# A change to a kernel

A Trainium2 kernel in raw Bass. Each change is traced through the code before it is run; then its result is given, and at the end why.

## The reference

~~~python
import numpy as np
import jax
import jax.numpy as jnp
def _softmax(x, axis=-1):
    return jax.nn.softmax(x, axis=axis)
def _gelu(x):
    return jax.nn.gelu(x, approximate=True)
def _silu(x):
    return jax.nn.silu(x)
def _sigmoid(x):
    return jax.nn.sigmoid(x)
def _layernorm(x, axis=-1, eps=1e-05):
    m = jnp.mean(x, axis=axis, keepdims=True)
    v = jnp.var(x, axis=axis, keepdims=True)
    return (x - m) / jnp.sqrt(v + eps)
def _scatter_add(tgt, idx, src, axis=0):
    return tgt.at[idx].add(src)
def _segment_sum(src, seg, n):
    return jax.ops.segment_sum(src, seg, n)
kernel_name = 'mk_macaron_d1_jaxref_r4_28c420'
def setup_inputs(seed: int=0):
    np.random.seed(seed)
    _w = jnp.asarray
    def _L0_attn_setup():
        import jax, jax.numpy as jnp
        import numpy as np
        EMB = 256
        HEADS = 16
        HEADSIZE = EMB // HEADS
        EPS = 1e-05
        def _layernorm(x, g, b):
            m = jnp.mean(x, axis=-1, keepdims=True)
            v = jnp.mean((x - m) ** 2, axis=-1, keepdims=True)
            return (x - m) * jax.lax.rsqrt(v + EPS) * g + b
        key = jax.random.key(seed)
        ks = jax.random.split(key, 6)
        B, T = (4, 512)
        s = 1.0 / np.sqrt(EMB)
        return {'x': jax.random.normal(ks[0], (B, T, EMB), dtype=jnp.float32), 'Wk': jax.random.normal(ks[1], (EMB, EMB), dtype=jnp.float32) * s, 'Wq': jax.random.normal(ks[2], (EMB, EMB), dtype=jnp.float32) * s, 'Wv': jax.random.normal(ks[3], (EMB, EMB), dtype=jnp.float32) * s, 'Wo': jax.random.normal(ks[4], (EMB, EMB), dtype=jnp.float32) * s, 'bo': jnp.zeros((EMB,), dtype=jnp.float32), 'kln_g': jnp.ones((HEADSIZE,), dtype=jnp.float32), 'kln_b': jnp.zeros((HEADSIZE,), dtype=jnp.float32), 'qln_g': jnp.ones((HEADSIZE,), dtype=jnp.float32), 'qln_b': jnp.zeros((HEADSIZE,), dtype=jnp.float32)}
    _L0_attn_in = _L0_attn_setup()
    def _L0_ffn_setup():
        import jax, jax.numpy as jnp
        import numpy as np
        B, S, D = (8, 1024, 256)
        E, R, K = (6, 16, 2)
        key = jax.random.key(seed)
        ks = jax.random.split(key, 9)
        sc = 0.02
        return {'x': jax.random.normal(ks[0], (B, S, D), jnp.float32), 'base_W': jax.random.normal(ks[1], (D, D), jnp.float32) * sc, 'base_b': jax.random.normal(ks[2], (D,), jnp.float32) * sc, 'shared_A': jax.random.normal(ks[3], (R, D), jnp.float32) * sc, 'shared_B': jax.random.normal(ks[4], (D, R), jnp.float32) * sc, 'routed_A': jax.random.normal(ks[5], (E, R, D), jnp.float32) * sc, 'routed_B': jax.random.normal(ks[6], (E, D, R), jnp.float32) * sc, 'router_W': jax.random.normal(ks[7], (E, D), jnp.float32) * sc, 'router_b': jax.random.normal(ks[8], (E,), jnp.float32) * sc}
    _L0_ffn_in = _L0_ffn_setup()
    _d = {'L0_attn_x': _L0_attn_in['x'], 'L0_attn_Wk': _L0_attn_in['Wk'], 'L0_attn_Wq': _L0_attn_in['Wq'], 'L0_attn_Wv': _L0_attn_in['Wv'], 'L0_attn_Wo': _L0_attn_in['Wo'], 'L0_attn_bo': _L0_attn_in['bo'], 'L0_attn_kln_g': _L0_attn_in['kln_g'], 'L0_attn_kln_b': _L0_attn_in['kln_b'], 'L0_attn_qln_g': _L0_attn_in['qln_g'], 'L0_attn_qln_b': _L0_attn_in['qln_b'], 'L0_ffn_base_W': _L0_ffn_in['base_W'], 'L0_ffn_base_b': _L0_ffn_in['base_b'], 'L0_ffn_shared_A': _L0_ffn_in['shared_A'], 'L0_ffn_shared_B': _L0_ffn_in['shared_B'], 'L0_ffn_routed_A': _L0_ffn_in['routed_A'], 'L0_ffn_routed_B': _L0_ffn_in['routed_B'], 'L0_ffn_router_W': _L0_ffn_in['router_W'], 'L0_ffn_router_b': _L0_ffn_in['router_b']}
    _x0 = _d['L0_attn_x']
    _d['L0_attn_x'] = jax.random.normal(jax.random.fold_in(jax.random.key(seed), 1), (1, 4096, 256), dtype=_x0.dtype)
    del _x0
    return _d
def reference(L0_attn_x, L0_attn_Wk, L0_attn_Wq, L0_attn_Wv, L0_attn_Wo, L0_attn_bo, L0_attn_kln_g, L0_attn_kln_b, L0_attn_qln_g, L0_attn_qln_b, L0_ffn_base_W, L0_ffn_base_b, L0_ffn_shared_A, L0_ffn_shared_B, L0_ffn_routed_A, L0_ffn_routed_B, L0_ffn_router_W, L0_ffn_router_b):
    def _L0_attn_ref(x, Wk, Wq, Wv, Wo, bo, kln_g, kln_b, qln_g, qln_b):
        import jax, jax.numpy as jnp
        import numpy as np
        EMB = 256
        HEADS = 16
        HEADSIZE = EMB // HEADS
        EPS = 1e-05
        def _layernorm(x, g, b):
            m = jnp.mean(x, axis=-1, keepdims=True)
            v = jnp.mean((x - m) ** 2, axis=-1, keepdims=True)
            return (x - m) * jax.lax.rsqrt(v + EPS) * g + b
        B, T, E = x.shape
        k = jnp.einsum('bte,fe->btf', x, Wk).reshape(B, T, HEADS, HEADSIZE)
        q = jnp.einsum('bte,fe->btf', x, Wq).reshape(B, T, HEADS, HEADSIZE)
        v = jnp.einsum('bte,fe->btf', x, Wv).reshape(B, T, HEADS, HEADSIZE)
        k = _layernorm(k, kln_g, kln_b)
        q = _layernorm(q, qln_g, qln_b)
        scale = E ** (-0.25)
        q = q * scale
        k = k * scale
        dot = jnp.einsum('bihd,bjhd->bhij', q, k)
        causal = jnp.triu(jnp.ones((T, T), dtype=bool), k=1)
        dot = jnp.where(causal, -jnp.inf, dot)
        att = jax.nn.softmax(dot, axis=-1)
        out = jnp.einsum('bhij,bjhd->bihd', att, v).reshape(B, T, E)
        return jnp.einsum('bte,fe->btf', out, Wo) + bo
    def _L0_ffn_ref(x, base_W, base_b, shared_A, shared_B, routed_A, routed_B, router_W, router_b):
        import jax, jax.numpy as jnp
        import numpy as np
        B, S, D = (8, 1024, 256)
        E, R, K = (6, 16, 2)
        base_out = jax.lax.stop_gradient(jnp.einsum('bsi,oi->bso', x, base_W) + base_b)
        shared_out = jnp.einsum('bsr,or->bso', jnp.einsum('bsi,ri->bsr', x, shared_A), shared_B)
        logits = jnp.einsum('bsi,ei->bse', x, router_W) + router_b
        gate = jax.nn.softmax(logits, axis=-1)
        topk_w, topk_i = jax.lax.top_k(gate, K)
        sparse_w = jnp.sum(jax.nn.one_hot(topk_i, E, dtype=gate.dtype) * topk_w[..., None], axis=-2)
        sparse_w = sparse_w / (jnp.sum(sparse_w, axis=-1, keepdims=True) + 1e-06)
        h = jnp.einsum('bsi,eri->bser', x, routed_A)
        routed_outs = jnp.einsum('bser,eor->bseo', h, routed_B)
        routed_out = jnp.einsum('bseo,bse->bso', routed_outs, sparse_w)
        return base_out + shared_out + routed_out
    x = L0_attn_x
    x = x + 0.5 * _L0_ffn_ref(_layernorm(x, axis=-1), L0_ffn_base_W, L0_ffn_base_b, L0_ffn_shared_A, L0_ffn_shared_B, L0_ffn_routed_A, L0_ffn_routed_B, L0_ffn_router_W, L0_ffn_router_b)
    x = x + _L0_attn_ref(_layernorm(x, axis=-1), L0_attn_Wk, L0_attn_Wq, L0_attn_Wv, L0_attn_Wo, L0_attn_bo, L0_attn_kln_g, L0_attn_kln_b, L0_attn_qln_g, L0_attn_qln_b)
    x = x + 0.5 * _L0_ffn_ref(_layernorm(x, axis=-1), L0_ffn_base_W, L0_ffn_base_b, L0_ffn_shared_A, L0_ffn_shared_B, L0_ffn_routed_A, L0_ffn_routed_B, L0_ffn_router_W, L0_ffn_router_b)
    return x
_drawn_inputs = setup_inputs
def setup_inputs(seed=0):
    import zlib
    import numpy as np
    out = dict(_drawn_inputs(seed))
    spreads = {'L0_attn_bo': (0.0, 0.1),
     'L0_attn_kln_g': (1.0, 0.6),
     'L0_attn_kln_b': (0.0, 2.0),
     'L0_attn_qln_g': (1.0, 0.6),
     'L0_attn_qln_b': (0.0, 2.0)}
    factors = {'L0_attn_Wk': 2.803,
     'L0_attn_Wq': 2.767,
     'L0_ffn_routed_A': 3.387,
     'L0_ffn_routed_B': 3.393,
     'L0_ffn_router_W': 4.249,
     'L0_ffn_router_b': 8.0}
    for name, (base, spread) in spreads.items():
        noise = np.random.default_rng([zlib.crc32(name.encode()), seed]).standard_normal(out[name].shape)
        drawn = base * np.exp(spread * noise) if base else spread * noise
        out[name] = jnp.asarray(drawn.astype(out[name].dtype))
    for name, factor in factors.items():
        out[name] = (out[name] * factor).astype(out[name].dtype)
    return out
~~~

## The kernel

This version passes the check below. Parts that the changes do not touch are left out, as marked.

~~~python
import concourse.bass as bass
from concourse import mybir
from contextlib import ExitStack
import itertools
import math
F32 = mybir.dt.float32
F16 = mybir.dt.float16
BF16 = mybir.dt.bfloat16
I32 = mybir.dt.int32
ALU = mybir.AluOpType
ACTF = mybir.ActivationFunctionType
AX = mybir.AxisListType
T, D = 4096, 256
P = 128
NT = T // P
NH, HS = 16, 16
NE, R = 6, 16
NR = (NE + 1) * R
NA = NR + NE
EPS = 1e-5
CH = 512
NC = T // CH
TC = CH // P
GH = 4
# ... lines 25 to 27 left out
HR = 64
PARTS = (0, 0, 1), (0, 1, 0)
SH = 3 * HS
SHIFT = 256.0
NEG = -1e30
SAFE = 60.0
# ... lines 34 to 39 stand in the diff
START_BANKS = (7, 5, 4, 3)
END_BANKS = (7, 0, 1, 2, 3, 4, 5)
# ... lines 42 to 65 left out
UNITS, BATCHES = attention_units()
NU = len(UNITS)
BATCH_OF = {u: b for b, batch in enumerate(BATCHES) for u in batch[2]}
UNIT0 = [min(u for u in range(NU) if UNITS[u][0] == c) for c in range(NC)] + [NU]
GROUP_UNITS = {(c, g): [u for u in range(NU) if UNITS[u][:2] == (c, g)] for c in range(NC) for g in range(NG)}
# ... lines 71 to 83 stand in the diff
    yield 1.5, f"weigh{f}", c
    yield 1.5, f"turnin{f}", c
    for a in range(2):
        yield 2.5, f"outer{f}", (c, a)
# ... lines 88 to 115 left out
    for stage, a in (("turnout", 1), ("projout", 0), ("projout", 1)):
# ... lines 117 to 133 left out
    after = {("scale0", (0, 1)): [("sizes", 0)], ("turn0", (0, 1)): [("weight", 0)], ("route0", (0, 2)): [("weight", 1), ("weight", 2)],
             ("turnin0", 0): [("sizes", 1)], ("outer0", (0, 1)): [("weight", 3), ("weight", 4), ("weight", 5), ("weight", 6)]}
    for _, stage, n in front(0, 0, 0):
# ... lines 137 to 178 left out
        _, stage, n = next(chains[k])
# ... lines 180 to 200 left out
        for stage, n in side.get(place, []):
# ... lines 202 to 229 left out
    for _, b in values:
# ... lines 231 to 234 left out
    for _, k in groups:
        yield "divide", k
    for _, stage, n in itertools.chain(output(NC - 1), back(NC - 1)):
        yield stage, n
ORDER = list(schedule())
# ... lines 240 to 243 left out
        for _, stage, n in front(0, 0, c):
            yield stage, n
    for _, stage, n in prepare(c):
        yield stage, n
BANK_STAGES = ("sizes", "turn0", "turn1", "turn2", "inner0", "inner1", "turnin0", "turnin1", "outer0", "outer1", "qk", "value", "heads",
               "projout")
SPLIT_STAGES = ("turn0", "turn1", "turn2", "turnin0", "turnin1")
def on_scalar(stage, n):
# ... lines 252 to 255 left out
    if stage in ("turn1", "value"):
# ... lines 257 to 262 left out
class Step:
    def __init__(self, sem):
        self.sem, self.n = sem, 0
    def up(self):
        self.n += 1
        return self.sem, 1
# ... lines 269 to 275 stand in the diff
        self.ready, self.read, self.read_act = s("ready"), s("read"), s("read_act")
        self.own = Step(s("own"))
        self.w_turned, self.w_high, self.w_ok, self.sid_ok = s("w_turned"), s("w_high"), s("w_ok"), s("sid_ok")
        self.high_act = s("high_act")
# ... lines 280 to 289 stand in the diff
        for stage, n in order:
            rotate = rotate and stage != "scores"
# ... lines 292 to 303 stand in the diff
                self.done[stage, n] = held[b] = (reader, count[reader])
def heads(t_):
    return t_.rearrange("p (h c) -> p h c", c=HS)
def build(nc, ap, out, always_general=False):
    ctx = ExitStack()
    with ctx:
        def sb(name, shape, dt=F32):
            return ctx.enter_context(nc.sbuf_tensor(name, shape, dt))
        def semaphore(name):
            return ctx.enter_context(nc.semaphore(name))
        parts_d = nc.dram_tensor("parts_d", [2, 2, NH * HS, T], F16, kind="Internal").ap()
# ... lines 315 to 317 left out
        keys = sb("keys", [P, NH // 2, T], F16)
# ... lines 319 to 329 left out
        mh = ring[:, GEN0 + 3 * NH:GEN0 + 4 * NH].bitcast(F16)
# ... lines 331 to 341 stand in the diff
        qT = (sq, sb("qT", [P, CH]))
        split = sb("split", [P, 2, 4, CH], F16)
        oT = sb("oT", [P, CH])
# ... lines 345 to 347 left out
        ident = sb("ident", [P, P])
# ... lines 349 to 353 left out
        baseT = sb("baseT", [P, 2, 2, D], F16)
        aT = sb("aT", [P, 2, 2, NA], F16)
        bT = sb("bT", [NR + 1, 2, D], F16)
        qkT = sb("qkT", [P, 2, 2, 2 * D], F16)
# ... lines 358 to 378 left out
        mv = [sb(f"mv{i}", [P, TC, 2]) for i in range(3)]
        rstd = [sb(f"rstd{i}", [P, TC]) for i in range(3)]
# ... lines 381 to 391 left out
        def bank(b, n=1):
            return ps[:, b * CH:(b + n) * CH]
        x_in = [semaphore(f"x_in{c}") for c in range(NC)]
        out_done = [semaphore(f"out_done{c}") for c in range(NC)]
        W_IN = [semaphore(f"w_in{k}") for k in range(NW)]
        W_NEED = [48, 16, 16 * 5, 16, 16, 16, 16]
        gains_in, rows_in, vec_in, gains_out = (semaphore(q) for q in ("gains_in", "rows_in", "vec_in", "gains_out"))
        sums_zero, sums_ok = semaphore("sums_zero"), semaphore("sums_ok")
        ones_in, shift_in = semaphore("ones_in"), semaphore("shift_in")
        const, zeroed, bnd = (semaphore(q) for q in ("const", "zeroed", "bnd"))
        gen_in, gen_mm, gen_max, gen_tr, gen_copy, gen_out = (semaphore(q) for q in (
            "gen_in", "gen_mm", "gen_max", "gen_tr", "gen_copy", "gen_out"))
        s_ok, exp_ok, mask_ok, pv, acc_read, bo_ok, att_ok = (semaphore(q) for q in (
            "s_ok", "exp_ok", "mask_ok", "pv", "acc_read", "bo_ok", "att_ok"))
        def att_parts(c):
# ... lines 407 to 413 stand in the diff
        x_v = ap["x"][0].rearrange("(n p) d -> p n d", p=P)
        NCONST = 21
        gen_parts = {}
        GEN = {n: [(h, k, j0) for h in range(NH) for k, j0 in enumerate(range(0, (n + 1) * P, 4 * CH))] for n in range(NT)}
        GEN_AT = [sum(len(GEN[m]) for m in range(n)) for n in range(NT + 1)]
        block = ctx.enter_context(nc.Block())
        def weigh(e, K, f, c):
            e.wait_ge(K.wt_ok[f], c + 1)
            e.wait_ge(*K.done[f"inner{f}", c])
            e.tensor_copy(h4[f][:, :, NR:NR + 1], power[0][:, 6:7].unsqueeze(1).broadcast_to([P, TC, 1])).then_inc(K.hw_ok[f], 1)
            e.tensor_tensor(h4[f][:, :, 0:NR].rearrange("p n (e r) -> p n e r", r=R), h4[f][:, :, 0:NR].rearrange("p n (e r) -> p n e r", r=R),
                            wt[f][:, :, :].unsqueeze(3).broadcast_to([P, TC, NE + 1, R]), ALU.mult).then_inc(K.hw_ok[f], 1)
        def square(e, K, n):
            if n >= 1:
                e.wait_ge(K.ss_ok, n)
            if n >= TC and n % TC == 0:
                e.wait_ge(K.high_ok, n)
                e.wait_ge(K.low_ok, n)
            e.wait_ge(*K.done["qk", n])
            e.tensor_tensor(sq[:, :], qn[:, n % TC, :], qn[:, n % TC, :], ALU.mult).then_inc(K.sq_ok, 1)
        def low(e, K, c, b):
            k = TC * c + BLOCKS.index(b)
            e.wait_ge(K.high_ok, k + 1)
            e.tensor_tensor(split[:, 1, b, :], qT[k % 2][:, :], split[:, 0, b, :], ALU.subtract).then_inc(K.low_ok, 1)
# ... lines 438 to 443 left out
        def weight_target(k, part):
            b = bank(k % 3)
            if k == 0:
                return aT[:, part, :, :], b[:, 0:2 * NA].rearrange("p (a c) -> p a c", a=2)
            if k == 2:
# ... lines 449 to 466 stand in the diff
                sp.dma_start(x_main(c), x_v[:, c * TC:(c + 1) * TC, :]).then_inc(x_in[c], 16)
            def write_parts(K, c, b):
                k, t = TC * c + BLOCKS.index(b), slice(c * CH, (c + 1) * CH)
                sp.wait_ge(K.low_ok, k + 1)
                sp.dma_start(parts_d[:, b // 2, b % 2 * P:(b % 2 + 1) * P, t].rearrange("s p t -> p s t"), split[:, :, b, :]).then_inc(K.parts_out[b], 16)
                if b >= 2:
                    sp.wait_ge(K.parts_out[b], 16 * (c + 1))
# ... lines 474 to 480 stand in the diff
                    sp.wait_ge(s_ok, GROUP_UNITS[c - 1, g][-1] + 1)
                sp.wait_ge(K.parts_out[g // 2], 16 * (c + 1))
                rows = parts_d[:, 0, g * GH * HS:(g + 1) * GH * HS, t].rearrange("s (p e d) t -> s e d p t", p=2, e=2)
                shifts = shift_d[:, g * GH:(g + 1) * GH, t].rearrange("s (p e) t -> e s p t", e=2)
                for e in range(2):
                    for i, s in enumerate(PARTS[0]):
                        sp.dma_start(queries[HR * e + HS * i:HR * e + HS * (i + 1), 2 * g:2 * g + 2, :], rows[s, e]).then_inc(K.q_in[g], 16)
                    sp.dma_start(queries[HR * e + SH:HR * e + SH + 2, 2 * g:2 * g + 2, :], shifts[e]).then_inc(K.q_in[g], 16)
# ... lines 489 to 516 left out
            value = sp.value_load(flag[0:1, 0:1], min_val=0, max_val=1)
# ... lines 518 to 537 left out
            for stage, n in ORDER:
                if stage == "outer1":
                    c, a = n
# ... lines 541 to 546 stand in the diff
                    fetch(main, *n)
                elif stage == "load" and n < NC:
# ... lines 549 to 553 left out
        def _(pool):
# ... lines 555 to 583 left out
            for stage, n in ORDER:
# ... lines 585 to 588 left out
                elif stage in ("moments0", "moments1", "moments2") and n[1] == 1:
                    ln = int(stage[-1])
# ... lines 591 to 608 left out
        def _(act):
# ... lines 610 to 620 left out
            def squares(weights):
                for k in weights:
                    raw = raw_a[0:NA, :] if k == 0 else raw_b if k == 2 else wraw[:, k, :, :]
                    rows = NA if k == 0 else P
# ... lines 625 to 629 left out
                    act.activation(scrap, raw, ACTF.Square, bias=0.0, scale=1.0, accum_out=sums[0:rows, col:col + 1]).then_inc(sums_ok, 1)
            squares(range(3))
            for stage, n in ORDER:
                if (stage, n) == ("sizes", 1):
                    squares(range(3, NW))
                elif stage == "weight":
                    dst, src = weight_target(n, 0)
# ... lines 637 to 644 stand in the diff
                    f = int(stage[-1])
                    act.wait_ge(main.lg_ok[f], n[0] + 1)
                    act.activation(ex[f][:, :, :], lg[f][:, :, :], ACTF.Exp, bias=0.0, scale=1.0).then_inc(main.ex_ok[f], 1)
                elif stage == "exp":
# ... lines 649 to 652 left out
                    act.activation(probs[:, u % RING, :], bank(2 * (u % SLOTS), 2), ACTF.Exp, bias=0.0, scale=1.0).then_inc(exp_ok, 1)
        @block.vector
        def _(dve):
# ... lines 656 to 668 left out
            def moments(K, ln, c, k):
# ... lines 670 to 679 left out
                else:
                    dve.wait_ge(*own.at())
                    for i in range(TC):
                        dve.bn_aggr(mv[ln][:, i, :], st[ln][:, i, :]).then_inc(*own.up())
                    dve.wait_ge(*own.at())
                    m = dve.tensor_scalar(var[ln][:, 0, :], mv[ln][:, :, 1], EPS, None, ALU.add)
                    if K is main:
                        m.then_inc(K.var_ok[ln], 1)
                    else:
                        m.then_inc(*own.up())
                        rsqrt_seed(own, rstd[ln][:, :], var[ln][:, 0, :], var[ln][:, 1, :])
                        rsqrt_steps(own, rstd[ln][:, :], var[ln][:, 0, :], var[ln][:, 1, :], 3)
            def scale(K, ln, c, a):
                x = K.x(c)
# ... lines 694 to 718 stand in the diff
                dve.tensor_scalar(wf[:, :], bank(K.bank[key])[:, 0:4], 1e-30, 1e30, ALU.max, ALU.min).then_inc(K.read, 1)
                dve.wait_ge(*K.done[key])
# ... lines 721 to 759 left out
            def weight_low(K, k):
                high, src = weight_target(k, 0)
                dve.wait_ge(K.w_high, k + 1)
                dve.tensor_tensor(weight_target(k, 1)[0], src, high, ALU.subtract).then_inc(K.w_ok, 1)
            def inner(K, f, c):
                key = (f"inner{f}", c)
# ... lines 766 to 792 left out
            def route(K, f, c, k):
# ... lines 794 to 814 left out
                else:
# ... lines 816 to 824 left out
                    dve.scalar_tensor_tensor(out=r[:, 3, :], in0=r[:, 1, :], scalar=1e-6, in1=r[:, 2, :], op0=ALU.mult, op1=ALU.add).then_inc(*own.up())
                    dve.wait_ge(*own.at())
                    dve.reciprocal(r[:, 3, :], r[:, 3, :]).then_inc(*own.up())
                    if c >= 1:
                        dve.wait_ge(K.hw_ok[f], 2 * c)
                    dve.wait_ge(*own.at())
                    dve.tensor_tensor(wt[f][:, :, 1:NE + 1], rank_, per_tile(3), ALU.mult).then_inc(K.wt_ok[f], 1)
            def outer(K, f, c, a):
                key, x = (f"outer{f}", (c, a)), K.x(c)[:, 2 * a:2 * a + 2, :]
                dve.wait_ge(K.ready, K.use[key])
                dve.scalar_tensor_tensor(out=x, in0=bank(K.bank[key]).rearrange("p (n d) -> p n d", n=2), scalar=power[0][:, 5:6], in1=x,
                                         op0=ALU.mult, op1=ALU.add).then_inc(K.read, 1)
# ... lines 837 to 839 left out
            def roots(K, c, k):
                v, y, z = (t_[:, :, :].rearrange("p n h -> p (n h)") for t_ in (ss, inv, tmp))
                if k == 0:
                    dve.wait_ge(K.ss_ok, TC * (c + 1))
                    for i in range(2):
                        part = ss[:, :, i * NH:(i + 1) * NH]
# ... lines 846 to 951 left out
            with dve.If(value == 0):
                for c in range(NC):
                    for stage, n in general_order(c):
                        if stage == "weight":
                            dst, src = weight_target(n, 0)
# ... lines 957 to 991 left out
            for stage, n in ORDER:
# ... lines 993 to 1001 left out
                elif stage == "divide":
                    g = n % NG
                    turned = oT[:, :].rearrange("p (q c) -> p q c", c=32)
                    dve.wait_ge(acc_read, n + 1)
                    dve.reciprocal(den[:, :], turned[:, :, HS]).then_inc(*main.own.up())
                    dve.wait_ge(*main.own.at())
                    dve.tensor_tensor(att[:, g // 2, :, g % 2 * HS:(g % 2 + 1) * HS], turned[:, :, 0:HS],
                                      den[:, :].unsqueeze(2).broadcast_to([P, CH // 32, HS]), ALU.mult).then_inc(*main.own.up())
                elif stage == "turnout":
                    c, i = n
                    back_ = (sq, qT[1])[i][:, :] if c == NC - 1 else area[2][:, i * CH:(i + 1) * CH]
                    parts = att_parts(c)
# ... lines 1014 to 1022 stand in the diff
                    dve.wait_ge(bo_ok, c + 1)
                    dve.wait_ge(main.ready, main.use[stage, n])
                    dve.scalar_tensor_tensor(out=x, in0=bank(main.bank[stage, n]).rearrange("p (n d) -> p n d", n=2), scalar=power[1][:, 6:7], in1=x,
                                             op0=ALU.mult, op1=ALU.add).then_inc(main.read, 1)
        @block.tensor
        def _(pe):
            def mm(o, lhsT, rhs, start, stop):
                return pe.matmul(o, lhsT, rhs, start=start, stop=stop, skip_group_check=True)
            def side_bank(K, key):
                if K.last[key]:
                    pe.wait_ge(*K.last[key])
                return bank(K.bank[key])
            def mm_parts(o, lhsT, rhs, start, stop):
                mm(o, lhsT(0), rhs(0), start, False)
                mm(o, lhsT(0), rhs(1), False, False)
                return mm(o, lhsT(1), rhs(0), False, stop)
            def sizes(K, s):
                key = ("sizes", s)
# ... lines 1041 to 1043 left out
                mm(b[:, 0:4], ones_sq, sums[:, 4 * s:4 * s + 4], True, True).then_inc(K.ready, 1)
            def weight(K, k):
# ... lines 1046 to 1050 left out
                for i, (src, rows, cols, at) in enumerate(blocks):
                    o, turner = bank(k % 3)[0:cols, at:at + rows], turners[0:rows, k, 0:rows]
                    if k in (3, 4):
# ... lines 1054 to 1081 stand in the diff
                    m = pe.transpose(b[0:NR + 1, i * P:(i + 1) * P], h4[f][:, i, :], ident[:, :])
                m.then_inc(K.ready, 1)
            def outer(K, f, c, a, parts=(0, 1)):
                key = (f"outer{f}", (c, a))
# ... lines 1086 to 1119 stand in the diff
                o = side_bank(K, ("heads", (c, b)))
                pe.wait_ge(K.norm_ok, TC * (c + 1))
                for i in range(TC):
                    m = pe.transpose(o[:, i * P:(i + 1) * P], qn[:, i, b * P:(b + 1) * P], ident[:, :])
                m.then_inc(K.ready, 1)
# ... lines 1125 to 1147 left out
            with pe.If(flag_value == 0):
                for c in range(NC):
                    for stage, n in general_order(c):
                        front_and_heads(gen, stage, n)
                    for n in range(TC * c, TC * (c + 1)):
# ... lines 1153 to 1159 stand in the diff
                            w, half = min(4 * CH, (n + 1) * P - j0), slice(HR * (h % 2), HR * (h % 2) + SH + 2)
                            if GEN_AT[n] + i >= 1:
# ... lines 1162 to 1177 left out
            def scores(u):
                c, g, blocks, _ = UNITS[u]
                if u >= SLOTS:
                    pe.wait_ge(exp_ok, u - SLOTS + 1)
                elif u == 0:
                    pe.wait_ge(main.w_ok, NW)
                    pe.wait_ge(ones_in, 32)
                    for key in side_last:
                        pe.wait_ge(*key)
# ... lines 1187 to 1193 stand in the diff
                           queries[half, h // 2, q0:q0 + w], True, True)
                m.then_inc(s_ok, 1)
            def values(b):
# ... lines 1197 to 1201 left out
                if first and g == 0:
                    for a in range(2):
                        pe.wait_ge(*main.done["value", (c, a)])
                if masked:
                    pe.wait_ge(mask_ok, MASKED[units[-1]])
                else:
                    pe.wait_ge(exp_ok, units[-1] + 1)
                blocks = sorted([(q0, h % GH, h, j, w, u, bk, col) for u in units for h, j, q0, w, bk, col in UNITS[u][2]])
# ... lines 1210 to 1216 stand in the diff
                if stage == "scores":
                    scores(n)
                elif stage == "values":
                    values(n)
                elif stage == "projout":
                    c, a = n
                    b = side_bank(main, (stage, n))
# ... lines 1224 to 1230 stand in the diff
                    turn(main, 2, *n)
                elif stage == "inner1":
                    inner(main, 1, n)
# ... lines 1234 to 1261 left out
~~~

## The check

Each version is built for the chip and then run in the instruction-level simulator with its race detector on. The run must end, and the outputs must be finite and agree with the reference within bounds. A version can fail by a data race, a semaphore race, a deadlock, NaN or inf, wrong values, a read of memory that it has not written, or a refusal by the build. The simulator fills memory that was never written with NaN and refuses most reads of bytes that still belong to an earlier tile. The race detector takes semaphore waits and drains, with what follows from them, as order. Queue order serves between TensorE's matmuls and transposes, except in the row-tile case below; on another engine it does not order a compute instruction's write after an earlier compute instruction's read, whatever the distance. It also counts as data races, when nothing orders them, two engines on one PSUM bank and 32-partition quadrant, reads included; two matmuls from different row tiles of one tiling mode into one bank and quadrant; and two Pool instructions in which different Q7 cores both read or both write the same 16 partitions, the cores being counted from each operand's start partition. A wait on an engine's compute instruction covers its earlier compute instructions. Most reads of SBUF or PSUM bytes last written under another tensor's name are refused, padding included.

## Change 1, to the kernel above

~~~diff
--- before.py
+++ after.py
@@ -34,6 +34,7 @@
 SCALE = float(D) ** -0.25
 SLOTS = 3
 LONG = 3
+QUEUED_FRONT, QUEUED_PREPARE, QUEUED_BACK = 1, 1, NC - 1
 RING = 5
 XS = 4
 ACC, SIDE = 6, 7
@@ -71,13 +72,24 @@
 MASKED = [sum(UNITS[v][3] is not None for v in range(u + 1)) for u in range(NU)]
 GROUP_END = {b: NG * batch[0] + batch[1] for b, batch in enumerate(BATCHES) if batch[5]}
 LAST_BATCH = {k: b for b, k in GROUP_END.items()}
+def by_queue(stage, n):
+    if stage in ("turn0", "turnin0"):
+        return (n[0] if stage == "turn0" else n) >= QUEUED_FRONT
+    if stage == "turn1":
+        return n[0] >= QUEUED_PREPARE
+    return stage in ("turn2", "turnin1") and (n[0] if stage == "turn2" else n) < QUEUED_BACK
 def front(f, ln, c):
     yield 1.7, f"moments{ln}", (c, 0)
     yield 1.7, f"moments{ln}", (c, 1)
-    for a in range(2):
-        yield 0.8, f"scale{ln}", (c, a)
-    for a in range(2):
-        yield 1.5, f"turn{ln}", (c, a)
+    if by_queue(f"turn{ln}", (c, 0)):
+        for a in range(2):
+            yield 0.8, f"scale{ln}", (c, a)
+            yield 1.5, f"turn{ln}", (c, a)
+    else:
+        for a in range(2):
+            yield 0.8, f"scale{ln}", (c, a)
+        for a in range(2):
+            yield 1.5, f"turn{ln}", (c, a)
     yield 2, f"inner{f}", c
     for k in range(3):
         yield 1.2, f"route{f}", (c, k)
@@ -269,7 +281,7 @@
     def at(self):
         return self.sem, self.n
 class Pass:
-    def __init__(self, name, semaphore, order, banks, scalar, x, x_in, fronts, free=None):
+    def __init__(self, name, semaphore, order, banks, scalar, x, x_in, fronts, free=None, queue=None):
         def s(q):
             return semaphore(f"{name}_{q}")
         self.x, self.x_in = x, x_in
@@ -280,10 +292,15 @@
         self.xn_ok, self.var_ok, self.rstd_ok = ([s(f"{q}{i}") for i in range(fronts + 1)] for q in ("xn_ok", "var_ok", "rstd_ok"))
         self.lg_ok, self.ex_ok = ([s(f"{q}{i}") for i in range(fronts)] for q in ("lg_ok", "ex_ok"))
         self.wt_ok = [s(f"wt_ok{i}") for i in range(fronts)]
+        self.queue = queue if queue else lambda stage, n: False
+        if queue:
+            self.rows_ok, self.hrows_ok = [s(f"rows_ok{i}") for i in range(fronts + 1)], [s(f"hrows_ok{i}") for i in range(fronts)]
+            self.turned = [[s(f"turned{i}_{a}") for a in range(2)] for i in range(fronts + 1)]
+            self.hturned = [s(f"hturned{i}") for i in range(fronts)]
         self.hw_ok = [s(f"hw_ok{i}") for i in range(fronts)]
         self.sq_ok, self.ss_ok, self.norm_ok, self.high_ok, self.low_ok = (s(q) for q in ("sq_ok", "ss_ok", "norm_ok", "high_ok", "low_ok"))
         self.parts_out = [s(f"parts_out{b}") for b in range(4)]
-        self.k_in = [[s(f"k_in{c}_{i}") for i in range(2)] for c in range(NC)]
+        self.k_in = [[s(f"k_in{c}_{i}") for i in range(2)] for c in range(fronts)]
         self.q_in = [s(f"q_in{g}") for g in range(NG)]
         self.use, self.bank, self.done, self.last, self.scalar, self.high = {}, {}, {}, {}, scalar, {}
         held, count, rotate = {}, {self.read: 0, self.read_act: 0}, True
@@ -292,12 +309,12 @@
             if free and (stage, n) == ("exp", NU - 1):
                 rotate, banks = True, END_BANKS
                 held.update({b: free for b in END_BANKS if b != SIDE})
-            if stage in BANK_STAGES:
+            parts = stage in SPLIT_STAGES
+            if parts and scalar(stage, n):
+                self.high[stage, n] = (self.high_act, len(self.high) + 1)
+            if stage in BANK_STAGES and not self.queue(stage, n):
                 i = len(self.use)
                 b = banks[i % len(banks)] if rotate else SIDE
-                parts = stage in SPLIT_STAGES
-                if parts and scalar(stage, n):
-                    self.high[stage, n] = (self.high_act, len(self.high) + 1)
                 reader = self.read_act if scalar(stage, n) and not parts else self.read
                 count[reader] += 1
                 self.use[stage, n], self.bank[stage, n], self.last[stage, n] = i + 1, b, held.get(b)
@@ -331,11 +348,22 @@
         mT = ring[0:2 * NH, GEN0 + 4 * NH:GEN0 + 4 * NH + P // 2].bitcast(F16)
         area = [sb("area0", [P, 2 * CH]), sb("area1", [P, 4 * CH]), sb("area2", [P, 2 * CH])]
         xn = [q[:, 0:TC * D].rearrange("p (n d) -> p n d", n=TC) for q in area]
-        hT = [area[q][0:NR + 1, 0:CH].bitcast(F16).rearrange("p (s t) -> p s t", s=2) for q in (0, 2)]
         h4 = [area[q][:, CH:CH + TC * (NR + 1)].rearrange("p (n c) -> p n c", n=TC) for q in (0, 2)]
+        def low_half(q, i):
+            return q[:, i * CH:(i + 1) * CH].bitcast(F16)
+        def normed(K, ln, c, a):
+            if ln != 1 and K.queue(f"turn{ln}", (c, a)):
+                a = 0
+            return xn[ln][:, 2 * a:2 * a + 2, :]
+        def parts_rows(ln, a):
+            return low_half(area[ln], 2 + a if ln == 1 else 1)
+        def hrows(f):
+            return low_half(area[2 * f], 0)
+        def hT(K, f, c):
+            return low_half(area[2 * f], 1 if K.queue(f"turnin{f}", c) else 0).rearrange("p (n s t) -> p n s t", n=TC, s=2)
         qn = area[1][:, :].rearrange("p (n c) -> p n c", n=TC)
-        xnT = [sb(f"xnT{i}", [P, 2, 2, CH], F16) for i in range(3)]
-        turners = xnT[2][:, :, :, :].rearrange("p s a t -> p (s a t)").bitcast(F32).rearrange("p (k c) -> p k c", c=P)
+        xnT = [sb(f"xnT{i}", [P, TC, 2, 2, P], F16) for i in range(3)]
+        turners = xnT[2][:, :, :, :, :].rearrange("p n s a t -> p (n s a t)").bitcast(F32).rearrange("p (k c) -> p k c", c=P)
         ones_sq = turners[:, NW, :]
         centring = area[2][:, 0:P]
         sq = sb("sq", [P, CH])
@@ -407,7 +435,7 @@
             return xnT[1 if c == NC - 1 else 2]
         def x_main(c):
             return x_all[:, c % XS, :, :]
-        main = Pass("m", semaphore, ORDER, START_BANKS, on_scalar, x_main, lambda c: (x_in[c], 16), 2, (exp_ok, NU))
+        main = Pass("m", semaphore, ORDER, START_BANKS, on_scalar, x_main, lambda c: (x_in[c], 16), 2, (exp_ok, NU), by_queue)
         gen = Pass("g", semaphore, [q for c in range(NC) for q in general_order(c)], (SIDE,), lambda *_: False, lambda c: xg,
                    lambda c: (gen_in, 16 * (c + 1)), 1)
         out_v = out[0].rearrange("(n p) d -> p n d", p=P)
@@ -449,18 +477,36 @@
                 return bT[0:NR + 1, part, :], b[0:NR + 1, 0:D]
             dst = {1: baseT[:, part, :, :], 3: qkT[:, part, :, 0:D], 4: qkT[:, part, :, D:2 * D], 5: vT[:, part, :, :], 6: woT[:, part, :, :]}[k]
             return dst, b.rearrange("p (a c) -> p a c", a=2)
-        def moved(stage, n, b, part=0):
+        def moved(K, stage, n, part=0):
             if stage in ("turn0", "turn1", "turn2"):
                 c, a = n
                 i = int(stage[-1])
-                return xnT[i][:, part, :, a * D:(a + 1) * D], bank(b).rearrange("p (b t) -> p b t", b=2)
+                if K.queue(stage, n):
+                    rows = parts_rows(i, a).rearrange("p (n s d) -> p n s d", n=2, s=2)
+                    return rows[:, :, part, :], normed(K, i, c, a)
+                return (xnT[i][:, 2 * a:2 * a + 2, part, :, :].rearrange("p n b t -> p b n t"),
+                        bank(K.bank[stage, n]).rearrange("p (b n t) -> p b n t", b=2, n=2))
             if stage in ("turnin0", "turnin1"):
-                return hT[int(stage[-1])][:, part, :], bank(b)[0:NR + 1, :]
+                f = int(stage[-1])
+                if K.queue(stage, n):
+                    return hrows(f).rearrange("p (n s c) -> p n s c", n=TC, s=2)[:, :, part, 0:NR + 1], h4[f]
+                return hT(K, f, n)[0:NR + 1, :, part, :], bank(K.bank[stage, n])[0:NR + 1, :].rearrange("p (n t) -> p n t", n=TC)
+            b = K.bank[stage, n]
             if stage == "qk":
                 return qn[:, n % TC, :], bank(b)
             c, a = n
             n0 = c * TC + 2 * a
             return vf[:, n0:n0 + 2, :, 0:HS], bank(b).rearrange("p (n h c) -> p n h c", n=2, c=HS)
+        def wait_rows(e, stage, n):
+            if stage in ("turnin0", "turnin1"):
+                e.wait_ge(main.hw_ok[int(stage[-1])], 2 * (n + 1))
+            else:
+                c, a = n
+                e.wait_ge(main.xn_ok[int(stage[-1])], 2 * c + a + 1)
+                if a == 1 and stage != "turn1":
+                    e.wait_ge(main.turned[int(stage[-1])][0], 16 * turns_before(stage, c + 1))
+        def turns_before(stage, c):
+            return sum(by_queue(stage, m if stage in ("turnin0", "turnin1") else (m, 0)) for m in range(c))
         @block.sync
         def _(sp):
             def load_x(c):
@@ -474,7 +520,22 @@
                     rows = parts_d[:, 1, b % 2 * P:(b % 2 + 1) * P, t].rearrange("s (p e d) t -> s e d p t", p=4, e=2)
                     for e in range(2):
                         for i, s in enumerate(PARTS[1]):
-                            sp.dma_start(keys[HR * e + HS * i:HR * e + HS * (i + 1), b % 2 * 4:b % 2 * 4 + 4, t], rows[s, e]).then_inc(K.k_in[c][b % 2], 16)
+                            sp.dma_start(keys[HR * e + HS * i:HR * e + HS * (i + 1), b % 2 * 4:b % 2 * 4 + 4, t], rows[s, e]).then_inc(K.k_in[c % len(K.k_in)][b % 2], 16)
+            def turn_rows(K, ln, c, a):
+                sp.wait_ge(K.rows_ok[ln], 2 * turns_before(f"turn{ln}", c) + a + 1)
+                if c >= 1 and ln == 1:
+                    for n in range(TC * (c - 1), TC * c):
+                        sp.wait_ge(*K.done["qk", n])
+                    for i in range(2):
+                        sp.wait_ge(*K.done["value", (c - 1, i)])
+                elif c >= 1:
+                    sp.wait_ge(*K.done[f"outer{ln // 2}", (c - 1, 1)])
+                if ln == 2:
+                    sp.wait_ge(*K.done["projout", (min(c + 1, NC - 2), 1)])
+                sp.dma_start_transpose(xnT[ln][:, 2 * a:2 * a + 2, :, :, :].rearrange("p n s b t -> p (n s b) t"), parts_rows(ln, a)).then_inc(K.turned[ln][a], 16)
+            def turn_hrows(K, f, c):
+                sp.wait_ge(K.hrows_ok[f], turns_before(f"turnin{f}", c) + 1)
+                sp.dma_start_transpose(hT(K, f, c).rearrange("p n s t -> p (n s) t"), hrows(f)).then_inc(K.hturned[f], 16)
             def fetch(K, c, g):
                 t = slice(c * CH, (c + 1) * CH)
                 if K is main and c >= 1:
@@ -541,6 +602,10 @@
                     n0 = c * TC + 2 * a
                     sp.wait_ge(*main.done["outer1", n])
                     sp.dma_start(out_v[:, n0:n0 + 2, :], x_main(c)[:, 2 * a:2 * a + 2, :]).then_inc(out_done[c], 16)
+                elif stage in ("turn0", "turn1", "turn2") and by_queue(stage, n):
+                    turn_rows(main, int(stage[-1]), *n)
+                elif stage in ("turnin0", "turnin1") and by_queue(stage, n):
+                    turn_hrows(main, int(stage[-1]), n)
                 elif stage == "heads":
                     write_parts(main, *n)
                 elif stage == "fetch":
@@ -637,8 +702,11 @@
                     act.wait_ge(main.w_turned, n + 1)
                     act.activation(dst, src, ACTF.Copy).then_inc(main.w_high, 1)
                 elif stage in BANK_STAGES and on_scalar(stage, n):
-                    act.wait_ge(main.ready, main.use[stage, n])
-                    dst, src = moved(stage, n, main.bank[stage, n])
+                    if by_queue(stage, n):
+                        wait_rows(act, stage, n)
+                    else:
+                        act.wait_ge(main.ready, main.use[stage, n])
+                    dst, src = moved(main, stage, n)
                     m = act.activation(dst, src, ACTF.Copy)
                     m.then_inc(main.high_act if stage in SPLIT_STAGES else main.read_act, 1)
                 elif stage in ("route0", "route1") and n[1] == 1:
@@ -694,25 +762,33 @@
                 dve.wait_ge(*K.own.at())
                 if K is main:
                     dve.wait_ge(K.rstd_ok[ln], c + 1)
-                for i in (2 * a, 2 * a + 1):
-                    m = dve.tensor_scalar(xn[ln][:, i, :], x[:, i, :], mv[ln][:, i, 0:1], rstd[ln][:, i:i + 1], ALU.subtract, ALU.mult)
+                if a == 1 and ln != 1 and K.queue(f"turn{ln}", (c, a)):
+                    dve.wait_ge(K.rows_ok[ln], 2 * turns_before(f"turn{ln}", c) + 1)
+                for i in range(2):
+                    n = 2 * a + i
+                    m = dve.tensor_scalar(normed(K, ln, c, a)[:, i, :], x[:, n, :], mv[ln][:, n, 0:1], rstd[ln][:, n:n + 1], ALU.subtract, ALU.mult)
                 m.then_inc(K.xn_ok[ln], 1)
             def move(K, stage, n):
-                dst, src = moved(stage, n, K.bank[stage, n])
+                dst, src = moved(K, stage, n)
                 if stage == "value":
                     dve.wait_ge(const, NCONST)
                 dve.wait_ge(K.ready, K.use[stage, n])
                 dve.tensor_copy(dst, src).then_inc(K.read, 1)
             def move_parts(K, stage, n):
-                high, src = moved(stage, n, K.bank[stage, n])
-                low = moved(stage, n, K.bank[stage, n], 1)[0]
+                high, src = moved(K, stage, n)
+                low = moved(K, stage, n, 1)[0]
+                queued, i = K.queue(stage, n), int(stage[-1])
                 if K.scalar(stage, n):
                     dve.wait_ge(*K.high[stage, n])
                 else:
-                    dve.wait_ge(K.ready, K.use[stage, n])
+                    if queued:
+                        wait_rows(dve, stage, n)
+                    else:
+                        dve.wait_ge(K.ready, K.use[stage, n])
                     dve.tensor_copy(high, src).then_inc(*K.own.up())
                     dve.wait_ge(*K.own.at())
-                dve.tensor_tensor(low, src, high, ALU.subtract).then_inc(K.read, 1)
+                done = K.read if not queued else K.rows_ok[i] if stage in ("turn0", "turn1", "turn2") else K.hrows_ok[i]
+                dve.tensor_tensor(low, src, high, ALU.subtract).then_inc(done, 1)
             def sizes(K, s):
                 own, key = K.own, ("sizes", s)
                 dve.wait_ge(K.ready, K.use[key])
@@ -1014,9 +1090,10 @@
                     dve.wait_ge(*main.own.at())
                     dve.transpose(back_, att[:, i, :, :].rearrange("p q c -> p (q c)")).then_inc(*main.own.up())
                     dve.wait_ge(*main.own.at())
-                    dve.tensor_copy(parts[:, 0, i, :], back_).then_inc(*main.own.up())
+                    back_, high, rest = back_.rearrange("p (n t) -> p n t", n=TC), parts[:, :, 0, i, :], parts[:, :, 1, i, :]
+                    dve.tensor_copy(high, back_).then_inc(*main.own.up())
                     dve.wait_ge(*main.own.at())
-                    dve.tensor_tensor(parts[:, 1, i, :], back_, parts[:, 0, i, :], ALU.subtract).then_inc(att_ok, 1)
+                    dve.tensor_tensor(rest, back_, high, ALU.subtract).then_inc(att_ok, 1)
                 elif stage == "projout":
                     c, a = n
                     x = x_main(c)[:, 2 * a:2 * a + 2, :]
@@ -1054,28 +1131,37 @@
                         o, turner = o.rearrange("p (g h d) -> p g h d", g=2, d=HS), turner.rearrange("p (h g d) -> p g h d", g=2, d=HS)
                     m = mm(o, src, turner, i == 0, i == len(blocks) - 1)
                 m.then_inc(K.w_turned, 1)
+            def wait_turned(K, ln, c):
+                for a in range(2):
+                    if K.queue(f"turn{ln}", (c, a)):
+                        pe.wait_ge(K.turned[ln][a], 16 * turns_before(f"turn{ln}", c + 1))
+                    else:
+                        pe.wait_ge(*K.done[f"turn{ln}", (c, a)])
             def turn(K, ln, c, a):
                 key = (f"turn{ln}", (c, a))
+                if K.queue(*key):
+                    return
                 b = side_bank(K, key)
                 pe.wait_ge(const, NCONST)
                 pe.wait_ge(K.xn_ok[ln], 2 * c + a + 1)
                 for ib in range(2):
                     for i in range(2):
-                        m = pe.transpose(b[:, ib * D + i * P:ib * D + (i + 1) * P], xn[ln][:, 2 * a + i, ib * P:(ib + 1) * P], ident[:, :])
+                        m = pe.transpose(b[:, ib * D + i * P:ib * D + (i + 1) * P], normed(K, ln, c, a)[:, i, ib * P:(ib + 1) * P], ident[:, :])
                 m.then_inc(K.ready, 1)
             def inner(K, f, c):
                 key = (f"inner{f}", c)
                 b = side_bank(K, key)
                 pe.wait_ge(K.w_ok, 1)
-                for a in range(2):
-                    pe.wait_ge(*K.done[f"turn{2 * f}", (c, a)])
+                wait_turned(K, 2 * f, c)
                 for i in range(TC):
                     for ib in range(2):
-                        m = mm_parts(b[:, i * NA:(i + 1) * NA], lambda s: xnT[2 * f][:, s, ib, i * P:(i + 1) * P], lambda s: aT[:, s, ib, :],
+                        m = mm_parts(b[:, i * NA:(i + 1) * NA], lambda s: xnT[2 * f][:, i, s, ib, :], lambda s: aT[:, s, ib, :],
                                      i == 0 and ib == 0, i == TC - 1 and ib == 1)
                 m.then_inc(K.ready, 1)
             def turn_inner(K, f, c):
                 key = (f"turnin{f}", c)
+                if K.queue(*key):
+                    return
                 b = side_bank(K, key)
                 pe.wait_ge(K.hw_ok[f], 2 * (c + 1))
                 for i in range(TC):
@@ -1086,34 +1172,35 @@
                 b = side_bank(K, key) if 0 in parts else bank(K.bank[key])
                 pe.wait_ge(K.w_ok, 3)
                 if 1 in parts:
-                    pe.wait_ge(*K.done[f"turnin{f}", c])
+                    if K.queue(f"turnin{f}", c):
+                        pe.wait_ge(K.hturned[f], 16 * turns_before(f"turnin{f}", c + 1))
+                    else:
+                        pe.wait_ge(*K.done[f"turnin{f}", c])
                 for i in range(2):
-                    t = slice((2 * a + i) * P, (2 * a + i + 1) * P)
+                    t = 2 * a + i
                     o = b[:, i * D:(i + 1) * D]
                     for ib in range(2):
                         if 0 in parts:
-                            mm_parts(o, lambda s: xnT[2 * f][:, s, ib, t], lambda s: baseT[:, s, ib, :], i == 0 and ib == 0, False)
+                            mm_parts(o, lambda s: xnT[2 * f][:, t, s, ib, :], lambda s: baseT[:, s, ib, :], i == 0 and ib == 0, False)
                     if 1 in parts:
-                        m = mm_parts(o, lambda s: hT[f][:, s, t], lambda s: bT[:, s, :], False, i == 1)
+                        m = mm_parts(o, lambda s: hT(K, f, c)[0:NR + 1, t, s, :], lambda s: bT[:, s, :], False, i == 1)
                 if 1 in parts:
                     m.then_inc(K.ready, 1)
             def project(K, n):
-                c, t = n // TC, slice(n % TC * P, (n % TC + 1) * P)
+                c = n // TC
                 b = side_bank(K, ("qk", n))
                 pe.wait_ge(K.w_ok, 5)
-                for i in range(2):
-                    pe.wait_ge(*K.done["turn1", (c, i)])
+                wait_turned(K, 1, c)
                 for ib in range(2):
-                    m = mm_parts(b, lambda s: xnT[1][:, s, ib, t], lambda s: qkT[:, s, ib, :], ib == 0, ib == 1)
+                    m = mm_parts(b, lambda s: xnT[1][:, n % TC, s, ib, :], lambda s: qkT[:, s, ib, :], ib == 0, ib == 1)
                 m.then_inc(K.ready, 1)
             def value(K, c, a):
                 b = side_bank(K, ("value", (c, a)))
                 pe.wait_ge(K.w_ok, 6)
-                for i in range(2):
-                    pe.wait_ge(*K.done["turn1", (c, i)])
+                wait_turned(K, 1, c)
                 for i in range(2):
                     for ib in range(2):
-                        m = mm_parts(b[:, i * D:(i + 1) * D], lambda s: xnT[1][:, s, ib, (2 * a + i) * P:(2 * a + i + 1) * P],
+                        m = mm_parts(b[:, i * D:(i + 1) * D], lambda s: xnT[1][:, 2 * a + i, s, ib, :],
                                      lambda s: vT[:, s, ib, :], i == 0 and ib == 0, i == 1 and ib == 1)
                 m.then_inc(K.ready, 1)
             def turn_heads(K, c, b):
@@ -1153,7 +1240,7 @@
                         pe.wait_ge(gen.w_ok, NW)
                         pe.wait_ge(ones_in, 32)
                         for i in range(2):
-                            pe.wait_ge(gen.k_in[c][i], 6 * 16)
+                            pe.wait_ge(gen.k_in[0][i], 6 * 16 * (c + 1))
                         for g in range(NG):
                             pe.wait_ge(gen.q_in[g], FETCH * (c + 1))
                         for i, (h, k, j0) in enumerate(GEN[n]):
@@ -1187,7 +1274,7 @@
                 if u == GROUP_UNITS[c, g][0]:
                     pe.wait_ge(main.q_in[g], FETCH * (c + 1))
                     if g % 2 == 0:
-                        pe.wait_ge(main.k_in[c][g // 2], 6 * 16)
+                        pe.wait_ge(main.k_in[c % 2][g // 2], 6 * 16 * (c // 2 + 1))
                 for h, j, q0, w, b, col in blocks:
                     half = slice(HR * (h % 2), HR * (h % 2) + SH + 2)
                     m = mm(bank(2 * (u % SLOTS) + b)[:, col:col + w], keys[half, h // 2, j * P:(j + 1) * P],
@@ -1210,7 +1297,7 @@
                 for q0, k, h, j, w, u, bk, col in blocks:
                     m = mm(bank(ACC)[32 * k:32 * k + VL, q0:q0 + w], vf[:, j, HEAD[h], :], probs[:, u % RING, bk * CH + col:bk * CH + col + w], first, last)
                 m.then_inc(pv, 1)
-            before = [q for q in ORDER[:ORDER.index(("scores", 0))] if q[0] in BANK_STAGES]
+            before = [q for q in ORDER[:ORDER.index(("scores", 0))] if q in main.bank]
             side_last = [main.done[[q for q in before if main.bank[q] == b][-1]] for b in START_BANKS[1:]]
             for stage, n in ORDER:
                 front_and_heads(main, stage, n)
@@ -1224,7 +1311,7 @@
                     pe.wait_ge(att_ok, 2 * (c + 1))
                     for i in range(2):
                         for ib in range(2):
-                            m = mm_parts(b[:, i * D:(i + 1) * D], lambda s: att_parts(c)[:, s, ib, (2 * a + i) * P:(2 * a + i + 1) * P],
+                            m = mm_parts(b[:, i * D:(i + 1) * D], lambda s: att_parts(c)[:, 2 * a + i, s, ib, :],
                                          lambda s: woT[:, s, ib, :], i == 0 and ib == 0, i == 1 and ib == 1)
                     m.then_inc(main.ready, 1)
                 elif stage == "turn2":
~~~

### Trace

1. Hunks in order.
- `QUEUED_*`, `by_queue`: turn0/turnin0 and turn1 are queued for chunks 1..7, turn2/turnin1 for chunks 0..6.
- `front`: scale and turn alternate when queued.
- `Pass`: a `queue` argument; new semaphores `rows_ok`, `hrows_ok`, `turned`, `hturned`; `k_in` shrinks to `fronts` entries; queued stages get no bank.
- `area` views: `normed`, `parts_rows`, `hrows`, `hT`. `xnT` becomes [P, n, s, b, t].
- `moved`, `wait_rows`, `turns_before`.
- SP: `turn_rows`, `turn_hrows`, dispatch. ACT and DVE: the new waits and targets.
- turnout and projout: new `att_parts` layout.
- PE: `wait_turned`, early returns, new indices, `k_in` waits, `before`.

2. Layout of `area[0]`, 1024 fp32 columns. Queued `normed` is columns 0:512. `parts_rows` is 512:1024, that is 1024 fp16 = 2·2·256. `h4` is 512:964, `hrows` is 0:512 = 4·2·128 fp16, and queued `hT` is 512:1024. Every view fits. `area[1]` has 2048 columns: `xn[1]` 0:1024, rows at 1024:1536 and 1536:2048.

3. Transpose order. Rows are "(n s d)" with d = two blocks of 128, so input block j is (n, s, b). The destination is "p (n s b) t", [128, 8, 128]. For `hT`, the input is "(n s c)" with c = 128 and the destination "p (n s) t". The matmuls read `xnT[..][:, i, s, ib, :]` and `hT(...)[0:NR + 1, t, s, :]`, which agree. Data is fp16, SBUF to SBUF, issued from SP; the Trainium skill asks for 2-byte data, an SBUF destination and HWDGE. All transposes printed are on SP, hence one stream.

4. Counts for turn0. At c=1 `turns_before(.., 1)` is 0, so SP waits `rows_ok` 1 and then 2; PE waits `turned` ≥ 16. At c=4: 7, 8 and 64. At c=7: 13, 14 and 112. DVE raises `rows_ok` once per half. turn2 at c=0: 1, 2 and 16; at c=6: 13, 14 and 112. `hturned` has one transfer per queued chunk; its waits are likewise 16 times the count.

5. Can half 1 overwrite half 0 in `normed`? `scale` with a == 1 waits `rows_ok` for half 0's subtraction, and that subtraction waited for ACT's high copy when ACT made it. The rows buffer is shared as well; `wait_rows` waits `turned[..][0]` before writing half 1. The alternated `front` order keeps DVE from waiting on its own later instruction. Closed.

6. Does `h4` overwrite rows still being transposed? DVE's `inner` waits for PE's ready, and PE waited for both `turned`. Does `hrows` overwrite `normed` too soon? Its writer waits `hw_ok`, which follows `weigh`, which follows `done[inner]`, later than both subtractions. Does the `hT` transpose overwrite `h4` early? SP waits `hrows_ok`, raised by the last reader of `h4`. The next chunk's scale on columns 0:512 follows DVE's `outer`, whose ready follows `hturned`. All ordered by waits.

7. Are bytes of `hrows` unwritten? Only 113 of each 128 fp16 columns are written, while the DMA reads all 128. Those bytes lie in columns 0:512 of the same tensor, written by queued `scale` just before, so they are written under that name. They are halves of fp32 values and may look like fp16 NaN, but they land on partitions 113..127, which `[0:NR + 1]` leaves out. No arithmetic reads them; a copy does. A small doubt remains about how strict the simulator is with such a copy.

8. `xnT` reuse. For ln = 1, SP waits all four `qk` and both `value` of c−1, the readers of `xnT[1]`. For ln = 0 and 2 it waits `outer` (c−1, 1). For ln = 2 `xnT[2]` also holds `att_parts`, hence the wait on `projout` (min(c+1, 6), 1). If turn2 of c stood before projout of c+1 in ORDER, PE would stop at inner1. The lines giving that placement are left out. turnout's scratch is `area[2]` for c < 7 and `(sq, qT[1])` for c = 7; `att_parts` switches likewise. That fits a back chain of c running after output(c+1), with chunk 7's output the exception, as the `min` also assumes.

9. Rows of ln = 1 at columns 1024:2048 overlay `qn` tiles 2 and 3. Each heads transpose reads every `qn` tile, so whatever frees tiles 0 and 1 for `scale` needs all heads finished, which frees 2 and 3. The writer waits `xn_ok`. Then `qk` writes tile 2 only after `wait_turned` covers both halves.

10. `k_in` folding. Each chunk brings 2·3 = 6 DMAs of 16 per index. Main waits 96·(c//2+1): 96 for c = 0 and 1, 192 for 2, 384 for 7. Could chunk 2's increments meet chunk 0's wait? They follow `low_ok`, which follows PE's heads of chunk 2. With prepare(c+1) alongside chunk c, PE has passed chunk 0's waits by then; the exact schedule lines are left out. In the general pass PE runs heads of c+1 after the scores of c; `k_in` has one entry and the waits are 96·(c+1). No mix is visible.

11. SP blocks in order. The new waits at a turn depend on DVE and ACT work of that stage or earlier. The store for outer1 and the loads on recycled x slots also follow ORDER. A fetch waits for the last scores of its group; were it placed before them, a turn behind it could stall, but that placement is left out.

12. Semaphores: 3+2+6+2 = 13 added, while `k_in` falls from 32 to 6. The total drops. `xnT` keeps its size.

13. Operands: `moved` without a queue writes [p, b, n, t], three free dims, matching the bank view. turnout's `parts[:, :, 0, i, :]` has two free dims, and `back_` is reshaped the same way. `turners` takes the same bytes as before. In `Pass`, `high` is now set outside the bank branch, so queued stages on ACT still get their count. `before` is filtered by `main.bank`, so queued stages raise no missing key.

14. Weighing. The riskiest access is the transpose into `xnT[2]`, closed by the projout and outer1 waits provided the left-out order agrees; next is the padding in `hrows`, closed by `[0:NR + 1]`. No fault follows from the printed lines. The forecast is a pass, with deadlock the main remaining danger.

Verdict before the run: it passes the check (chance of passing: 71 in 100).

### Result

The version produced NaN or inf.

~~~text
NonfiniteError: area0 has 241 nan elements, 0.183868408203125%
~~~

## Trying a fix

The message reports 241 NaN elements in `area0`, 0.18387 percent of 131072, which is 128 partitions times the 1024 fp16 of `hrows(0)`. Step 7 met these bytes but cleared them because no arithmetic reads them. `moved` fills columns 0 to 112 of each 128; the 15 behind keep halves of the fp32 values that `scale` wrote through `normed`. Seven of the 15 are low halves: 128·8·7 = 7168 mantissa patterns, of which about one in 32 has an all-ones fp16 exponent, near 224. The line `sp.dma_start_transpose(hT(K, f, c)...` reads them, as `hrows(f)` whole is its source. `scale` rewrites them every chunk, so a repair that pads them where they stand must supply finite padding per chunk, after the last use of `normed` and before `hrows_ok`. `move_parts` does that for both values of `f`.

~~~diff
--- before.py
+++ after.py
@@ -788,4 +788,6 @@
                     dve.tensor_copy(high, src).then_inc(*K.own.up())
                     dve.wait_ge(*K.own.at())
+                if queued and stage in ("turnin0", "turnin1"):
+                    dve.memset(hrows(i).rearrange("p (m c) -> p m c", c=P)[:, :, NR + 1:P], 0.0)
                 done = K.read if not queued else K.rows_ok[i] if stage in ("turn0", "turn1", "turn2") else K.hrows_ok[i]
                 dve.tensor_tensor(low, src, high, ALU.subtract).then_inc(done, 1)
~~~

The memset zeroes the 15 spare columns of all eight blocks. It stands behind the wait for `hw_ok` or for ACT's copy, hence after both turns of `normed`, and the later subtraction's `hrows_ok` covers it before SP reads. It touches no column that holds data, and adds neither a semaphore nor a count. What remains is a fault hidden so far, likely in the left-out order: a deadlock, or a race around `xnT[2]` or `area[2]`. Chance of passing: 77 in 100.

The patched version passed the check.

The run confirms that finite padding is enough for the check; no chip ran it. The memset only quiets the check: every matmul operand holds the same values with it as without it. It keeps both queued turns, at one more DVE instruction per queued `turnin`. `weigh`, behind its `done` wait, was another place. "128 partitions times the 1024 fp16 of `hrows(0)`" is one reading: queued `hT` and `area0` in fp32 words have as many elements, and the message does not say which was counted.

## Why change 1 failed

The rule that decides the case is the check's own: NaN fails a version, and the message applies that to `area0`, an on-chip tensor and not an output. Before the change PE transposed `h4[f][:, i, :]`, 113 columns and no padding, and the fp16 parts were made afterwards from the bank.

By the code, a chip's results are likely unharmed: the NaN lands on partitions 113 to 127 of `hT`, which `[0:NR + 1]` leaves out of every matmul.

On a chip. Only the checker objects to this; by the code and the pages no harm to the result on a chip follows (not run).

The trace in hindsight. Step 7 reached the place and dropped it. It assumed that only bytes which reach a result matter, though the check lists NaN or inf as a failure beside wrong values, and the step itself left open how strict the simulator is with such a copy. It also never estimated how many such values there would be; over thousands of low halves per transpose, NaN is practically certain.

Step 14 repeated the error: it called the padding "closed by `[0:NR + 1]`" and ranked deadlock as the main danger. That slice protects the output, not the intermediate tensor. The patched version passed without any change to a wait or a count; the semaphore counts in step 4 and the 13 added against 32 to 6 in step 12 hold up on recount.

To carry over. When a padded block is moved whole through a reinterpreted view, check what bits the padding holds in the new dtype. Where the check rejects NaN on the way, it does not help that no later operand reads the padding.
